# A change to a kernel

A Trainium2 kernel in raw Bass. Each change is traced through the code before it is run; then its result is given, and at the end why.

## The inputs

The reference program's inputs, by name, type and shape:

~~~text
L0_attn_x: float32 [32, 512, 256]
L0_attn_decay_logit: float32 [256]
L0_attn_W: float32 [256, 256]
L0_attn_b: float32 [256]
L0_attn_conv_w: float32 [256, 1, 5]
L0_attn_conv_b: float32 [256]
L0_ffn_Wp1: float32 [256, 128]
L0_ffn_bp1: float32 [128]
L0_ffn_Wp2: float32 [128, 8]
L0_ffn_bp2: float32 [8]
L0_ffn_W1: float32 [8, 256, 512]
L0_ffn_b1: float32 [8, 512]
L0_ffn_W2: float32 [8, 512, 256]
L0_ffn_b2: float32 [8, 256]
L0_ffn_Wo: float32 [256, 256]
L0_ffn_bo: float32 [256]
L0_c: float32 [32, 256]
L0_wmod: float32 [256, 1536]
~~~

## The kernel

This version passes the check below. Parts that the changes do not touch are left out, as marked.

~~~python
import concourse.bass as bass
from concourse import mybir
from contextlib import ExitStack
def adaln_attention_ffn_kernel(nc, x, decay_logit, W, b, conv_w, conv_b, Wp1, bp1, Wp2, bp2,
                               W1, b1, W2, b2, Wo, bo, c_in, wmod, out):
    f32 = mybir.dt.float32
    f32r = mybir.dt.float32r
    u32 = mybir.dt.uint32
    ALU = mybir.AluOpType
    ACT = mybir.ActivationFunctionType
    P = 128
    B, T, D = x.shape
    E, _, F = W1.shape
    NAV = Wp1.shape[1]
    TAPS = conv_w.shape[2]
    PAD = (TAPS - 1) // 2
    TT = T // P
    DC = D // P
    FC = F // P
    TPB = 512 // D
    HB = TT // TPB
    NX = 6
    NMOD = 6 * D // 512
    EPS = 1e-5
    OUT_SCALE = 0.3
    GATE_MIN = 0.25
    SA, CA, GA, SB, CB, GB = (DC * n for n in range(6))
    GAB = 6 * DC
    MODS = 7 * DC
# ... lines 30 to 32 left out
    U_BETA = U_B1 + FC
    UPW = U_BETA + DC
    V_DECAY, V_B, V_CONV, V_BO, V_B1 = 0, DC, 2 * DC, 3 * DC, 4 * DC
    V_B2 = V_B1 + E * FC
    V_BP1 = V_B2 + E * DC
    VECS = V_BP1 + 1
# ... lines 39 to 41 left out
    with ExitStack() as ctx:
# ... lines 43 to 46 left out
        def sem(name):
            return ctx.enter_context(nc.semaphore(name))
        ident = sb("ident", [P, P])
        ident_r = sb("ident_r", [P, P], f32r)
        vec_rows = sb("vec_rows", [VECS, P])
        vecs = sb("vecs", [P, VECS])
# ... lines 53 to 64 left out
        mods = sb("mods", [P, MODS, B])
# ... lines 66 to 71 left out
        w1_raw = sb("w1_raw", [P, 2, DC, F])
        xr = sb("xr", [P, NX, TT, D])
        st1 = sb("st1", [P, TT, 6])
        mv1 = sb("mv1", [P, TT, 2])
        ve1 = sb("ve1", [P, TT])
        nm1 = sb("nm1", [P, TT])
        rstd1 = sb("rstd1", [P, TT])
        nmr1 = sb("nmr1", [P, TT])
        st2 = sb("st2", [P, TT, 6])
        mv2 = sb("mv2", [P, TT, 2])
        ve2 = sb("ve2", [P, TT])
        nm2 = sb("nm2", [P, TT])
        rstd2 = sb("rstd2", [P, TT])
        nmr2 = sb("nmr2", [P, TT])
        xn = sb("xn", [P, TT, D])
        h = sb("h", [P, DC, T + 2 * PAD])
        S = sb("S", [P, DC, T])
        S_hi = sb("S_hi", [P, DC, T], f32r)
        S_lo = sb("S_lo", [P, DC, T], f32r)
        rT = sb("rT", [P, DC, T])
        hid = sb("hid", [P, DC, T])
        hid_hi = sb("hid_hi", [P, 2, DC, T], f32r)
        hid_lo = sb("hid_lo", [P, 2, DC, T], f32r)
        nav = sb("nav", [P, 1])
        top8 = sb("top8", [1, 8])
        sel8 = sb("sel8", [1, 2, 8], u32)
        up_w = sb("up_w", [P, 2, UPW], f32r)
        down_w = sb("down_w", [P, 2, 2, DOWN], f32r)
        gbeta = sb("gbeta", [P, DC])
# ... lines 101 to 119 stand in the diff
        TR = [bank("TR0"), bank("TR1")]
        U = [bank("U0"), bank("U1")]
        Q = [bank("Q0"), bank("Q1")]
        s_vecs = sem("s_vecs")
        s_c = sem("s_c")
        s_w = sem("s_w")
        s_wo = sem("s_wo")
# ... lines 127 to 133 stand in the diff
        s_ident_r = sem("s_ident_r")
        s_cT = sem("s_cT")
        s_vecT = sem("s_vecT")
        s_sigmoid = sem("s_sigmoid")
# ... lines 138 to 142 left out
        s_mod_mm = sem("s_mod_mm")
        s_mod_rows = sem("s_mod_rows")
        s_modT = sem("s_modT")
# ... lines 146 to 148 left out
        s_mix_w = sem("s_mix_w")
# ... lines 150 to 153 left out
        s_w2T_mm = sem("s_w2T_mm")
        s_w2T = sem("s_w2T")
        s_comb = sem("s_comb")
        s_down_hi = sem("s_down_hi")
        s_down_lo = sem("s_down_lo")
        x_loaded = [sem(f"x_loaded{k}") for k in range(NX)]
        stored = [sem("stored0"), sem("stored1")]
        up_loaded = [sem("up_loaded0"), sem("up_loaded1")]
# ... lines 162 to 164 left out
        stats1_ready = sem("stats1_ready")
        rstd1_step = sem("rstd1_step")
        norm1_ready = sem("norm1_ready")
        xn1_ready = sem("xn1_ready")
        t1_done = sem("t1_done")
        h_ready = sem("h_ready")
        S_ready = sem("S_ready")
        S_hi_ready = sem("S_hi_ready")
        S_lo_ready = sem("S_lo_ready")
        mix_done = sem("mix_done")
        conv_step = [sem("conv_step0"), sem("conv_step1")]
        conv_done = sem("conv_done")
        r1_ready = sem("r1_ready")
        t2_done = sem("t2_done")
# ... lines 179 to 181 left out
        stats2_ready = sem("stats2_ready")
        rstd2_step = sem("rstd2_step")
        norm2_ready = sem("norm2_ready")
        xn2_ready = sem("xn2_ready")
        t3_done = sem("t3_done")
        hid_ready = sem("hid_ready")
        hid_hi_ready = sem("hid_hi_ready")
        hid_lo_ready = sem("hid_lo_ready")
        r_nav = sem("r_nav")
        nav_ready = sem("nav_ready")
        r_logits = sem("r_logits")
        top_ready = sem("top_ready")
        sel_ready = sem("sel_ready")
        up_done = sem("up_done")
# ... lines 196 to 198 left out
        gbeta_ready = sem("gbeta_ready")
        down_step = sem("down_step")
        down_done = sem("down_done")
        oT_ready = sem("oT_ready")
        t4_done = sem("t4_done")
# ... lines 204 to 215 stand in the diff
            if v > 0:
                eng.wait_ge(s, v)
        def row(r):
            return 0 <= r < B
        def col(n, r):
            return mods[:, n, r:r + 1]
        def g_taken(eng, i, f):
            if f < FC - 1:
                wait(eng, down_step, (FC - 1) * (i - 1) + f + 1 if i else 0)
            else:
                wait(eng, down_done, DC * i)
        block = ctx.enter_context(nc.Block())
        @block.sync
        def _(sp):
            def load_x(r):
# ... lines 231 to 239 stand in the diff
            def rows(v, n):
                return vec_rows[v:v + n, :]
            for dst, src in [(rows(V_DECAY, DC), decay_logit.rearrange("(r p) -> r p", p=P)),
                             (rows(V_B, DC), b.rearrange("(r p) -> r p", p=P)),
                             (rows(V_CONV, DC), conv_b.rearrange("(r p) -> r p", p=P)),
                             (rows(V_BO, DC), bo.rearrange("(r p) -> r p", p=P)),
                             (rows(V_B1, E * FC), b1.rearrange("e (r p) -> (e r) p", p=P)),
                             (rows(V_B2, E * DC), b2.rearrange("e (r p) -> (e r) p", p=P)),
# ... lines 248 to 292 stand in the diff
                wait(sp, down_done, DC * (r - 1))
# ... lines 294 to 299 stand in the diff
                if row(i - 1):
                    for k in range(HB):
# ... lines 302 to 318 stand in the diff
        def _(pool):
            nc.gpsimd.memset(ident[:, :], 0.0).then_inc(s_const, 1)
            nc.gpsimd.memset(minus_half[:, :], -0.5).then_inc(s_const, 1)
            nc.gpsimd.memset(h[:, :, :], 0.0).then_inc(s_const, 1)
            pool.wait_ge(s_const, 3)
            nc.gpsimd.affine_select(out=ident[:, :], in_=ident[:, :], compare_op=ALU.not_equal, fill=1.0,
                                    base=0, pattern=[[-1, P]], channel_multiplier=1).then_inc(s_const, 1)
            def norm(r, stats_ready, used, nm, ve, rstd, nmr, step, ready):
                pool.wait_ge(stats_ready, r + 1)
                wait(pool, used, TT * r)
                nc.gpsimd.tensor_tensor(rstd[:, :], ve[:, :], minus_half[:, :], ALU.pow).then_inc(step, 1)
                pool.wait_ge(step, r + 1)
                nc.gpsimd.tensor_tensor(nmr[:, :], nm[:, :], rstd[:, :], ALU.mult).then_inc(ready, 1)
            def w1_lo(e):
                pool.wait_ge(s_w1_hi, e + 1)
                room = split_room(e)
                nc.gpsimd.tensor_tensor(room[:, UP:2 * UP], w1_raw[:, e % 2].rearrange("p c f -> p (c f)"),
                                        room[:, 0:UP].bitcast(f32), ALU.subtract).then_inc(s_w1_lo, 1)
            def g_low(i, f):
                n = FC * i + f
# ... lines 339 to 356 stand in the diff
                    for c in range(DC):
# ... lines 358 to 395 stand in the diff
                wait(act, s_split_out[e % 4], 16 * (e // 4))
                nc.scalar.copy(split_room(e)[:, 0:UP], w1_raw[:, e % 2].rearrange("p c f -> p (c f)")).then_inc(s_w1_hi, 1)
            def w2T_copy(e):
                act.wait_ge(s_w2T_mm, e + 1)
                wait(act, s_comb, 2 * (e - 1))
                if e == 6:
# ... lines 402 to 407 stand in the diff
                for k in range(2):
                    act.wait_ge(s_comb, 2 * e + k + 1)
                    nc.scalar.activation(down_tab[:, e, 0, k * 512:(k + 1) * 512], Q[k][:, :], ACT.Copy,
                                         scale=OUT_SCALE).then_inc(s_down_hi, 1)
            def gelu(i, f):
                n = FC * i + f
                act.wait_ge(up_done, n + 1)
                wait(act, g_lo_ready, n - 1)
                nc.scalar.activation(g[:, f % 2], U[f % 2][:, :], ACT.Gelu,
                                     bias=up_w[:, i % 2, U_B1 + f:U_B1 + f + 1].bitcast(f32)).then_inc(gelu_out, 1)
            def g_high(i, f):
                n = FC * i + f
                act.wait_ge(gelu_out, n + 1)
# ... lines 421 to 457 stand in the diff
                    act.wait_ge(s_fresh, 1)
# ... lines 459 to 464 stand in the diff
                    r = i + 3
                    if r == 0:
                        act.wait_ge(s_const, 4)
                        act.wait_ge(s_mods, 1)
                    for c in range(DC):
                        act.wait_ge(t1_done, DC * r + c + 1)
                        wait(act, conv_done, DC * (r - 1) + c + 1)
# ... lines 472 to 487 stand in the diff
                    for c in range(DC):
# ... lines 489 to 516 stand in the diff
            dve.wait_ge(s_sigmoid, DC)
            for c in range(DC):
                nc.vector.tensor_tensor(silu_cT[:, c], sigmoid_cT[:, c], U[0][:, c * B:(c + 1) * B], ALU.mult).then_inc(s_silu, 1)
            dve.wait_ge(s_vecT, 1)
            nc.vector.tensor_copy(vecs[:, :], U[1][:, 0:VECS]).then_inc(s_vec_cols, 1)
            dve.wait_ge(s_const, 4)
            nc.vector.tensor_copy(ident_r[:, :], ident[:, :]).then_inc(s_ident_r, 1)
            dve.wait_ge(s_vec_cols, 1)
            nc.vector.tensor_tensor(bias_bc[:, :], vecs[:, V_B:V_B + DC], vecs[:, V_CONV:V_CONV + DC], ALU.add).then_inc(s_dve, 1)
            dve.wait_ge(s_keep, 1)
            nc.vector.tensor_scalar(fresh[:, :], keep[:, :], -1.0, 1.0, ALU.mult, ALU.add).then_inc(s_fresh, 1)
            def stats1(r):
                dve.wait_ge(x_loaded[r % NX], 16 * (r // NX + 1))
                for j in range(TT):
                    nc.vector.bn_stats(st1[:, j], xr[:, r % NX, j]).then_inc(st1_step, 1)
                wait(dve, norm1_ready, r)
                dve.wait_ge(st1_step, TT * (r + 1))
                for j in range(TT):
                    ins = nc.vector.bn_aggr(mv1[:, j], st1[:, j])
                ins.then_inc(aggr1, 1)
                dve.wait_ge(aggr1, r + 1)
                nc.vector.tensor_scalar_mul(nm1[:, :], mv1[:, :, 0], -1.0)
                nc.vector.tensor_scalar_add(ve1[:, :], mv1[:, :, 1], EPS).then_inc(stats1_ready, 1)
            def mods_setup():
                dve.wait_ge(s_modT, 1)
                view = Q[1][:, 0:6 * DC * B].rearrange("p (m r) -> p m r", r=B)
                nc.vector.tensor_copy(mods[:, SA:SA + DC], view[:, SA:SA + DC])
# ... lines 544 to 564 left out
            def expert(e):
                for k in range(2):
                    dve.wait_ge(s_down_hi, 2 * e + k + 1)
                    nc.vector.scalar_tensor_tensor(out=down_tab[:, e, 1, k * 512:(k + 1) * 512], in0=Q[k][:, :], scalar=OUT_SCALE,
                                                   in1=down_tab[:, e, 0, k * 512:(k + 1) * 512].bitcast(f32),
                                                   op0=ALU.mult, op1=ALU.subtract).then_inc(s_down_lo, 1)
            def conv(r, first, last):
                for k, c in CONV_ORDER[first:last]:
                    if k == 0:
                        dve.wait_ge(mix_done, DC * r + c + 1)
                    else:
                        dve.wait_ge(conv_step[c], (TAPS - 1) * r + k)
                    ins = nc.vector.scalar_tensor_tensor(out=Y[c][:, :], in0=h[:, c, k:k + T], scalar=taps[:, c, k:k + 1],
                                                         in1=Y[c][:, :], op0=ALU.mult, op1=ALU.add)
                    ins.then_inc(conv_step[c] if k < TAPS - 1 else conv_done, 1)
            def residual1(r):
                for k in range(HB):
                    ts = slice(k * TPB, (k + 1) * TPB)
                    dve.wait_ge(t2_done, HB * r + k + 1)
                    nc.vector.tensor_tensor(xr[:, r % NX, ts], xr[:, r % NX, ts], TR[k][:, :].rearrange("p (t d) -> p t d", d=D),
                                            ALU.add).then_inc(x1_ready, 1)
                    dve.wait_ge(x1_ready, HB * r + k + 1)
                    for j in range(k * TPB, (k + 1) * TPB):
                        nc.vector.bn_stats(st2[:, j], xr[:, r % NX, j]).then_inc(st2_step, 1)
                wait(dve, norm2_ready, r)
                dve.wait_ge(st2_step, TT * (r + 1))
                for j in range(TT):
                    ins = nc.vector.bn_aggr(mv2[:, j], st2[:, j])
                ins.then_inc(aggr2, 1)
                dve.wait_ge(aggr2, r + 1)
# ... lines 595 to 604 stand in the diff
                                                 0.0, ALU.mult, ALU.add).then_inc(S_ready, 1)
                    dve.wait_ge(S_ready, DC * r + c + 1)
                    nc.vector.tensor_copy(S_hi[:, c], S[:, c]).then_inc(S_hi_ready, 1)
            def slot(i):
                if row(i + 2):
# ... lines 610 to 628 stand in the diff
                    dve.wait_ge(s_betaT, 1)
                    for c in range(DC):
                        nc.vector.tensor_scalar(beta3[:, :, c], Y[1][:, c * E:(c + 1) * E], vecs[:, V_BO + c:V_BO + c + 1], OUT_SCALE,
                                                ALU.add, ALU.mult).then_inc(s_beta3, 1)
                    dve.wait_ge(s_mixT, DC)
# ... lines 634 to 670 stand in the diff
            for c in range(DC):
                ins = nc.tensor.transpose(U[0][:, c * B:(c + 1) * B], c_nat[:, c * P:(c + 1) * P], ident[0:B, 0:B])
            ins.then_inc(s_cT, 1)
            pe.wait_ge(s_vecs, VECS_LOADED)
            nc.tensor.transpose(U[1][:, 0:VECS], vec_rows[:, :], ident[0:VECS, 0:VECS]).then_inc(s_vecT, 1)
            pe.wait_ge(s_silu, DC)
            pe.wait_ge(s_vec_cols, 1)
            pe.wait_ge(s_wmod, 16 * DC * NMOD)
            for n in range(NMOD):
                for c in range(DC):
                    ins = mm((Y[0], Y[1], Q[0])[n][0:B, :], silu_cT[:, c], wmod_sb[c][n], start=(c == 0), stop=(c == DC - 1))
                ins.then_inc(s_mod_mm, 1)
            w2_transposes(0)
            pe.wait_ge(s_mod_rows, 1)
            pe.wait_ge(s_w, 16)
            for d in range(DC):
                for e in range(DC):
                    ins = nc.tensor.transpose(Y[0][:, d * D + e * P:d * D + (e + 1) * P], w_nat[:, e, d * P:(d + 1) * P], ident[:, :])
            ins.then_inc(s_wT, 1)
            for m in range(6 * DC):
                n, at = m * P // 512, m * P % 512
                pe.wait_ge(s_mod_rows, n + 1)
                ins = nc.tensor.transpose(Q[1][:, m * B:(m + 1) * B], mod_rows[n][:, at:at + P], ident[0:B, 0:B])
            ins.then_inc(s_modT, 1)
            pe.wait_ge(s_wo, 16)
            b2_view = vecs[:, V_B2:V_B2 + E * DC].rearrange("p (e c) -> p e c", c=DC)
# ... lines 697 to 700 left out
            def expert(e):
                if e + 1 < E:
                    w2_transposes(e + 1)
                pe.wait_ge(s_w2T, DC * (e + 1))
                for k in range(2):
                    if e == 0:
                        pe.wait_ge(s_mod_rows, NMOD)
                        pe.wait_ge(s_mods, 1)
                    wait(pe, s_down_lo, 2 * (e - 1) + k + 1 if e else 0)
                    for f in range(FC // 2):
                        fk = k * FC // 2 + f
                        for c in range(DC):
                            ins = mm(Q[k][:, f * D:(f + 1) * D], w2T(e)[:, c, fk * P:(fk + 1) * P], wo[:, c],
                                     start=(c == 0), stop=(c == DC - 1))
                    ins.then_inc(s_comb, 1)
# ... lines 716 to 730 left out
            def up(i, f):
                par, n = i % 2, FC * i + f
                if f == 0:
                    pe.wait_ge(up_loaded[par], 16 * (i // 2 + 1))
                    pe.wait_ge(hid_lo_ready, DC * (i + 1))
                    if i == 0:
                        pe.wait_ge(s_w2T, DC * E)
                wait(pe, gelu_out, n - 1)
                for c in range(DC):
                    w = c * F + f * P
                    mm(U[f % 2][:, :], up_w[:, par, UP + w:UP + w + P], hid_hi[:, par, c], start=(c == 0), stop=False)
                    mm(U[f % 2][:, :], up_w[:, par, w:w + P], hid_hi[:, par, c], start=False, stop=False)
                    ins = mm(U[f % 2][:, :], up_w[:, par, w:w + P], hid_lo[:, par, c], start=False, stop=(c == DC - 1))
                ins.then_inc(up_done, 1)
            def down_hid(i):
                par = i % 2
                wait(pe, o_ready, HB * i)
                if i == 0:
                    pe.wait_ge(s_down_lo, 2 * E)
                    pe.wait_ge(s_ident_r, 1)
                for c in range(DC):
                    mm(Q[c][:, :], ident_r[:, :], hid_lo[:, par, c], start=True, stop=False)
                    mm(Q[c][:, :], ident_r[:, :], hid_hi[:, par, c], start=False, stop=False)
            def down(i, f):
                par, n = i % 2, FC * i + f
                if f == 0:
                    pe.wait_ge(down_loaded[par], 16 * (i // 2 + 1))
                pe.wait_ge(g_hi_ready, n + 1)
                for c in range(DC):
                    w = f * D + c * P
                    mm(Q[c][:, :], down_w[:, par, 1, w:w + P], g_hi[:, f], start=False, stop=False)
                    mm(Q[c][:, :], down_w[:, par, 0, w:w + P], g_hi[:, f], start=False, stop=False)
                pe.wait_ge(g_lo_ready, n + 1)
                for c in range(DC):
                    w = f * D + c * P
                    ins = mm(Q[c][:, :], down_w[:, par, 0, w:w + P], g_lo[:, f], start=False, stop=(f == FC - 1))
                    if f == FC - 1:
                        ins.then_inc(down_done, 1)
                if f < FC - 1:
                    ins.then_inc(down_step, 1)
            def to_tokens(dst, src, done):
                for k in range(HB):
                    for t in range(TPB):
                        j = k * TPB + t
# ... lines 775 to 781 stand in the diff
                            pe.wait_ge(ready, TT * r + j + 1)
                        ins = nc.tensor.transpose(TR[c][:, j * P:(j + 1) * P], xn[:, j, c * P:(c + 1) * P], ident[:, :])
                    ins.then_inc(done, 1)
# ... lines 785 to 790 stand in the diff
                        pe.wait_ge(s_small, SMALL_LOADED)
                    pe.wait_ge(hid_ready, DC * (r + 1))
                    for c in range(DC):
# ... lines 794 to 814 stand in the diff
                    down(i, 1)
# ... lines 816 to 838 stand in the diff
        'L0_ffn_Wo', 'L0_ffn_bo', 'L0_c', 'L0_wmod']
_OUTS = [((32, 512, 256), 'float32')]
def kernel(**inputs):
# ... lines 842 to 858 left out
~~~

## The check

Each version is built for the chip and then run in the instruction-level simulator with its race detector on. The run must end, and the outputs must be finite and agree with the reference within bounds. A version can fail by a data race, a semaphore race, a deadlock, NaN or inf, wrong values, a read of memory that it has not written, or a refusal by the build. The simulator fills memory that was never written with NaN and refuses most reads of bytes that still belong to an earlier tile. The race detector takes semaphore waits and drains, with what follows from them, as order. Queue order serves between TensorE's matmuls and transposes, except in the row-tile case below; on another engine it does not order a compute instruction's write after an earlier compute instruction's read, whatever the distance. It also counts as data races, when nothing orders them, two engines on one PSUM bank and 32-partition quadrant, reads included; two matmuls from different row tiles of one tiling mode into one bank and quadrant; and two Pool instructions in which different Q7 cores both read or both write the same 16 partitions, the cores being counted from each operand's start partition. A wait on an engine's compute instruction covers its earlier compute instructions. Most reads of SBUF or PSUM bytes last written under another tensor's name are refused, padding included.

## Change 1, to the kernel above

~~~diff
--- before.py
+++ after.py
@@ -101,19 +101,22 @@
         g = sb("g", [P, 2, T])
         g_hi = sb("g_hi", [P, FC, T], f32r)
         g_lo = sb("g_lo", [P, FC, T], f32r)
-        w_nat = S[:, :, 0:D]
-        mixT = S[:, :, D:2 * D]
+        xn1 = S[:, :, :].rearrange("p c t -> p (c t)").rearrange("p (j d) -> p j d", d=D)
+        w_nat = xn[:, 0:DC]
+        mixT = xn[:, DC:2 * DC]
         def flat(n):
             return xr[:, n].rearrange("p t d -> p (t d)")
         wmod_sb = [[hid[:, 0], hid[:, 1], g[:, 0]], [g[:, 1], flat(5)[:, 0:512], flat(5)[:, 512:1024]]]
         mod_rows = [rT[0:B, 0], rT[0:B, 1], flat(2)[0:B, 0:512]]
-        w2_nat = [flat(4).rearrange("p (f d) -> p f d", d=D), flat(5).rearrange("p (f d) -> p f d", d=D)]
-        w2T_even = flat(3).rearrange("p (c f) -> p c f", f=F)
-        w2T_odd = g[:, :, :]
+        W2_AT = (3, 4, 5, 3, 4, 5, 4, 5)
+        def w2_nat(e):
+            return flat(W2_AT[e]).rearrange("p (f d) -> p f d", d=D)
+        def w2_nth(e):
+            return W2_AT[:e + 1].count(W2_AT[e])
         def w2T(e):
             if e % 2:
-                return w2T_odd
-            return w2T_even if e < 6 else w1_raw[:, 0]
+                return g[:, :, :]
+            return hid[:, :, :] if e < 6 else w1_raw[:, 0]
         def split_room(e):
             return up_w[:, e % 2, 0:2 * UP] if e % 4 < 2 else down_w[:, e % 2].rearrange("p k n -> p (k n)")
         Y = [bank("Y0"), bank("Y1")]
@@ -127,7 +130,7 @@
         s_wmod = sem("s_wmod")
         s_small = sem("s_small")
         s_w1 = [sem("s_w1a"), sem("s_w1b")]
-        s_w2 = [sem("s_w2a"), sem("s_w2b")]
+        s_w2 = {n: sem(f"s_w2_{n}") for n in (3, 4, 5)}
         s_split_out = [sem(f"s_split_out{k}") for k in range(4)]
         s_params = sem("s_params")
         s_const = sem("s_const")
@@ -204,12 +207,11 @@
         o_ready = sem("o_ready")
         VECS_LOADED = 16 * 7
         SMALL_LOADED = 16 * 4
-        CONV_HEAD = 5
-        CONV_MID = 1
+        CONV_HEAD = 4
         FIRST = -3
         CONV_ORDER = sorted(((k, c) for k in range(TAPS) for c in range(DC)), key=lambda kc: DC * kc[0] + (DC + 1) * kc[1])
-        EXPERTS_AT = {(-3, "t1"): (0, 1), (-2, "t1"): (2, 3), (-2, "t2"): (4,),
-                      (-1, "router"): (5,), (-1, "t1"): (6,), (-1, "t2"): (7,)}
+        EXPERTS_AT = {(-3, "t1"): (0, 1), (-2, "mix"): (2,), (-2, "t1"): (3,),
+                      (-1, "mix"): (4, 5), (-1, "t3"): (6,), (-1, "t1"): (7,)}
         def experts_at(i, place):
             return EXPERTS_AT.get((i, place), ())
         def wait(eng, s, v):
@@ -231,9 +233,6 @@
                 sp.dma_start(xr[:, r % NX], tok(x[r])).then_inc(x_loaded[r % NX], 16)
             def load_w1(e):
                 sp.dma_start(w1_raw[:, e % 2], W1[e].rearrange("(c p) f -> p c f", p=P)).then_inc(s_w1[e % 2], 16)
-            def load_w2(e):
-                wait(sp, s_w2T_mm, e - 1)
-                sp.dma_start(w2_nat[e % 2], W2[e].rearrange("(c p) d -> p c d", p=P)).then_inc(s_w2[e % 2], 16)
             def split_out(e):
                 sp.wait_ge(s_w1_lo, e + 1)
                 sp.dma_start(up_table[e, :, 0:2 * UP], split_room(e).bitcast(f32)).then_inc(s_split_out[e % 4], 16)
@@ -248,45 +247,36 @@
                              (rows(V_BP1, 1), bp1.rearrange("(r p) -> r p", p=P))]:
                 sp.dma_start(dst, src).then_inc(s_vecs, 16)
             load_x(0)
+            sp.dma_start(w_nat, W.rearrange("(c p) d -> p c d", p=P)).then_inc(s_w, 16)
             sp.dma_start(wo[:, :, :], Wo.rearrange("(c p) d -> p c d", p=P)).then_inc(s_wo, 16)
-            load_w2(0)
-            sp.dma_start(w_nat, W.rearrange("(c p) d -> p c d", p=P)).then_inc(s_w, 16)
             load_w1(0)
+            load_w1(1)
+            load_x(1)
             sp.dma_start(taps[:, :, :], conv_w.rearrange("(c p) o k -> p c (o k)", p=P)).then_inc(s_small, 16)
             sp.dma_start(wp1[:, :, :], Wp1.rearrange("(c p) n -> p c n", p=P)).then_inc(s_small, 16)
             sp.dma_start(wp2[:, :], Wp2).then_inc(s_small, 16)
             sp.dma_start(bp2_sb[:, :], bp2.rearrange("(o e) -> o e", o=1)).then_inc(s_small, 16)
-            load_w1(1)
-            load_x(1)
-            sp.wait_ge(s_mod_mm, NMOD)
-            load_w2(1)
             sp.wait_ge(s_vec_cols, 1)
             sp.dma_start(up_table.rearrange("e p n -> p e n")[:, :, U_B1:U_BETA],
                          vecs[:, V_B1:V_B1 + E * FC].rearrange("p (e f) -> p e f", f=FC)).then_inc(s_params, 16)
-            sp.wait_ge(s_modT, 1)
-            load_x(2)
             for e in range(E):
                 split_out(e)
                 if e + 2 < E:
                     load_w1(e + 2)
-                if e == 0:
+                if e == 1:
+                    sp.wait_ge(s_modT, 1)
+                    load_x(2)
                     sp.wait_ge(s_beta3, DC)
                     sp.dma_start(up_table.rearrange("e p n -> p e n")[:, :, U_BETA:UPW], beta3[:, :, :]).then_inc(s_params, 16)
-                if e in (1, 2, 3):
-                    load_w2(e + 1)
                 if e == 5:
-                    load_w2(5)
-            load_w2(6)
-            sp.wait_ge(s_comb, 2 * 5)
-            load_x(3)
-            load_w2(7)
+                    sp.wait_ge(s_w2T_mm, 4)
+                    load_x(3)
             def fetch(r):
                 par, half = r % 2, r // 2
                 if r == 0:
                     for k in range(4):
                         sp.wait_ge(s_split_out[k], 32)
                     sp.wait_ge(s_params, 32)
-                    sp.wait_ge(s_down_lo, 2 * E)
                 wait(sp, up_done, FC * (r - 1))
                 wait(sp, gelu_out, FC * (r - 1))
                 wait(sp, gbeta_ready, r - 1)
@@ -294,6 +284,8 @@
                 sp.wait_ge(sel_ready, r + 1)
                 e = sp.value_load(sel8[0:1, par, 0:1], min_val=0, max_val=E - 1)
                 sp.dma_start(up_w[:, par].bitcast(f32), up_table[bass.ds(e, 1)].rearrange("o p n -> p (o n)")).then_inc(up_loaded[par], 16)
+                if r == 0:
+                    sp.wait_ge(s_down_lo, 2 * E)
                 sp.dma_start(down_w[:, par].rearrange("p k n -> p (k n)").bitcast(f32),
                              down_tab[:, bass.ds(e, 1)].rearrange("p o k n -> p (o k n)").bitcast(f32)).then_inc(down_loaded[par], 16)
             for i in range(-1, B + 1):
@@ -302,17 +294,15 @@
                         sp.wait_ge(o_ready, HB * (i - 1) + k + 1)
                         ts = slice(k * TPB, (k + 1) * TPB)
                         sp.dma_start(tok(out[i - 1])[:, ts], xr[:, (i - 1) % NX, ts]).then_inc(stored[(i - 1) % 2], 16)
-                if row(i + 1):
-                    fetch(i + 1)
                 if row(i + 5):
                     r = i + 5
-                    if r == 4:
-                        sp.wait_ge(s_w2T_mm, 7)
-                    elif r == 5:
-                        sp.wait_ge(s_w2T_mm, 8)
+                    if r < NX:
+                        sp.wait_ge(s_w2T_mm, r + 3)
                     else:
                         sp.wait_ge(stored[(r - NX) % 2], 16 * HB * ((r - NX) // 2 + 1))
                     load_x(r)
+                if row(i + 1):
+                    fetch(i + 1)
             for q in stored:
                 sp.wait_ge(q, 16 * HB * B // 2)
         @block.gpsimd
@@ -339,18 +329,26 @@
                 g_taken(pool, i, f)
                 pool.wait_ge(g_hi_ready, n + 1)
                 nc.gpsimd.tensor_tensor(g_lo[:, f], g[:, f % 2], g_hi[:, f].bitcast(f32), ALU.subtract).then_inc(g_lo_ready, 1)
+            def norm1(r):
+                norm(r, stats1_ready, xn1_ready, nm1, ve1, rstd1, nmr1, rstd1_step, norm1_ready)
+            def s_low(r, c):
+                wait(pool, mix_done, DC * r)
+                pool.wait_ge(S_hi_ready, DC * r + c + 1)
+                nc.gpsimd.tensor_tensor(S_lo[:, c], S[:, c], S_hi[:, c].bitcast(f32), ALU.subtract).then_inc(S_lo_ready, 1)
             def slot(i):
-                if row(i + 3):
-                    norm(i + 3, stats1_ready, xn1_ready, nm1, ve1, rstd1, nmr1, rstd1_step, norm1_ready)
+                if row(i + 1):
+                    norm(i + 1, stats2_ready, xn2_ready, nm2, ve2, rstd2, nmr2, rstd2_step, norm2_ready)
                 if i == -3:
-                    for e in range(4):
-                        w1_lo(e)
-                if i == -2:
-                    for e in range(4, E):
-                        w1_lo(e)
+                    w1_lo(0)
+                    w1_lo(1)
+                    w1_lo(2)
                 if row(i):
                     g_low(i, 0)
                     g_low(i, 1)
+                    wait(pool, oT_ready, DC * i)
+                    pool.wait_ge(up_loaded[i % 2], 16 * (i // 2 + 1))
+                    nc.gpsimd.tensor_tensor(gbeta[:, :], up_w[:, i % 2, U_BETA:UPW].bitcast(f32), mods[:, GB:GB + DC, i],
+                                            ALU.mult).then_inc(gbeta_ready, 1)
                 if row(i + 1):
                     r = i + 1
                     wait(pool, up_done, FC * (r - 1))
@@ -358,38 +356,46 @@
                         pool.wait_ge(hid_hi_ready, DC * r + c + 1)
                         nc.gpsimd.tensor_tensor(hid_lo[:, r % 2, c], hid[:, c], hid_hi[:, r % 2, c].bitcast(f32),
                                                 ALU.subtract).then_inc(hid_lo_ready, 1)
-                if row(i):
-                    wait(pool, oT_ready, DC * i)
-                    pool.wait_ge(up_loaded[i % 2], 16 * (i // 2 + 1))
-                    nc.gpsimd.tensor_tensor(gbeta[:, :], up_w[:, i % 2, U_BETA:UPW].bitcast(f32), mods[:, GB:GB + DC, i],
-                                            ALU.mult).then_inc(gbeta_ready, 1)
+                if row(i + 4):
+                    norm1(i + 4)
+                if i == -2:
+                    w1_lo(5)
+                    w1_lo(6)
+                if row(i):
                     g_low(i, 2)
+                if row(i + 3):
+                    s_low(i + 3, 0)
+                if row(i):
                     g_low(i, 3)
-                if row(i + 2):
-                    norm(i + 2, stats2_ready, xn2_ready, nm2, ve2, rstd2, nmr2, rstd2_step, norm2_ready)
                 if row(i + 3):
-                    r = i + 3
-                    wait(pool, mix_done, DC * r)
-                    for c in range(DC):
-                        pool.wait_ge(S_hi_ready, DC * r + c + 1)
-                        nc.gpsimd.tensor_tensor(S_lo[:, c], S[:, c], S_hi[:, c].bitcast(f32), ALU.subtract).then_inc(S_lo_ready, 1)
-            for i in range(FIRST, B):
+                    s_low(i + 3, 1)
+                if i == -3:
+                    w1_lo(3)
+                    w1_lo(4)
+                if i == -2:
+                    w1_lo(7)
+            norm1(0)
+            for i in range(FIRST, B + 1):
                 slot(i)
         @block.scalar
         def _(act):
+            def load_w2(e):
+                act.dma_start(w2_nat(e), W2[e].rearrange("(c p) d -> p c d", p=P)).then_inc(s_w2[W2_AT[e]], 16)
             act.dma_start(c_nat[:, :], c_in).then_inc(s_c, 16)
             for n in range(NMOD):
                 for c in range(DC):
                     act.dma_start(wmod_sb[c][n], wmod[c * P:(c + 1) * P, n * 512:(n + 1) * 512]).then_inc(s_wmod, 16)
+            load_w2(0)
+            load_w2(1)
             act.wait_ge(s_cT, 1)
             for c in range(DC):
                 nc.scalar.activation(sigmoid_cT[:, c], U[0][:, c * B:(c + 1) * B], ACT.Sigmoid).then_inc(s_sigmoid, 1)
             act.wait_ge(s_vec_cols, 1)
             nc.scalar.activation(keep[:, :], vecs[:, V_DECAY:V_DECAY + DC], ACT.Sigmoid).then_inc(s_keep, 1)
-            def normalise(r, rstd, nmr, norm_ready, ready):
+            def normalise(r, to, rstd, nmr, norm_ready, ready):
                 act.wait_ge(norm_ready, r + 1)
                 for j in range(TT):
-                    nc.scalar.activation(xn[:, j], xr[:, r % NX, j], ACT.Identity, bias=nmr[:, j:j + 1],
+                    nc.scalar.activation(to[:, j], xr[:, r % NX, j], ACT.Identity, bias=nmr[:, j:j + 1],
                                          scale=rstd[:, j:j + 1]).then_inc(ready, 1)
             def w1_hi(e):
                 act.wait_ge(s_w1[e % 2], 16 * (e // 2 + 1))
@@ -402,6 +408,9 @@
                     act.wait_ge(s_w1_lo, 7)
                 for c in range(DC):
                     nc.scalar.copy(w2T(e)[:, c], U[c][:, :]).then_inc(s_w2T, 1)
+                nxt = [n for n in range(max(e + 1, 3), E) if W2_AT[n] == W2_AT[e]]
+                if nxt and e != 3:
+                    load_w2(nxt[0])
             def expert(e):
                 if e + 1 < E:
                     w2T_copy(e + 1)
@@ -421,37 +430,24 @@
                 g_taken(act, i, f)
                 nc.scalar.copy(g_hi[:, f], g[:, f % 2]).then_inc(g_hi_ready, 1)
             def slot(i):
-                if row(i):
-                    g_high(i, 0)
-                if row(i + 1):
-                    r = i + 1
-                    wait(act, hid_lo_ready, DC * r)
+                if row(i - 1):
+                    r = i - 1
+                    act.wait_ge(t2_done, HB * min(r + 3, B))
+                    act.wait_ge(gbeta_ready, r + 1)
                     for c in range(DC):
-                        act.wait_ge(t3_done, DC * r + c + 1)
-                        nc.scalar.activation(hid[:, c], TR[c][:, :], ACT.Identity, bias=col(SB + c, r),
-                                             scale=col(CB + c, r)).then_inc(hid_ready, 1)
-                if row(i):
-                    gelu(i, 1)
-                    g_high(i, 1)
-                if row(i + 1):
-                    r = i + 1
-                    act.wait_ge(r_nav, r + 1)
-                    nc.scalar.activation(nav[:, :], TR[0][:, 0:1], ACT.Gelu, bias=vecs[:, V_BP1:V_BP1 + 1]).then_inc(nav_ready, 1)
-                    wait(act, up_done, FC * (r - 1))
-                    for c in range(DC):
-                        act.wait_ge(hid_ready, DC * r + c + 1)
-                        nc.scalar.copy(hid_hi[:, r % 2, c], hid[:, c]).then_inc(hid_hi_ready, 1)
-                for e in experts_at(i, "router"):
-                    expert(e)
+                        act.wait_ge(down_done, DC * r + c + 1)
+                        nc.scalar.activation(rT[:, c], Q[c][:, :], ACT.Identity, bias=gbeta[:, c:c + 1],
+                                             scale=col(GB + c, r)).then_inc(oT_ready, 1)
                 if row(i + 3):
                     r = i + 3
-                    wait(act, t3_done, DC * (r - 1))
-                    normalise(r, rstd1, nmr1, norm1_ready, xn1_ready)
+                    wait(act, S_lo_ready, DC * r)
+                    normalise(r, xn1, rstd1, nmr1, norm1_ready, xn1_ready)
                 if i == -3:
                     w1_hi(0)
                     for n in range(NMOD):
                         act.wait_ge(s_mod_mm, n + 1)
                         nc.scalar.copy(mod_rows[n], (Y[0], Y[1], Q[0])[n][0:B, :]).then_inc(s_mod_rows, 1)
+                    load_w2(2)
                     w1_hi(1)
                     w2T_copy(0)
                     act.wait_ge(s_wT, 1)
@@ -459,6 +455,42 @@
                     for c in range(DC):
                         nc.scalar.activation(mixT[:, c], Y[0][:, c * D:(c + 1) * D], ACT.Copy,
                                              scale=fresh[:, c:c + 1]).then_inc(s_mixT, 1)
+                    w1_hi(2)
+                mix_experts = experts_at(i, "mix")
+                for e in mix_experts[:1]:
+                    expert(e)
+                if i == -2:
+                    w1_hi(5)
+                if row(i + 1):
+                    r = i + 1
+                    if r == 0:
+                        act.wait_ge(s_mix_w, 2)
+                    wait(act, t3_done, DC * r)
+                    normalise(r, xn, rstd2, nmr2, norm2_ready, xn2_ready)
+                for e in mix_experts[1:]:
+                    expert(e)
+                if row(i):
+                    gelu(i, 0)
+                    g_high(i, 0)
+                    gelu(i, 1)
+                    g_high(i, 1)
+                if row(i + 1):
+                    r = i + 1
+                    wait(act, hid_lo_ready, DC * r)
+                    for c in range(DC):
+                        act.wait_ge(t3_done, DC * r + c + 1)
+                        nc.scalar.activation(hid[:, c], TR[c][:, :], ACT.Identity, bias=col(SB + c, r),
+                                             scale=col(CB + c, r)).then_inc(hid_ready, 1)
+                    wait(act, up_done, FC * (r - 1))
+                    for c in range(DC):
+                        act.wait_ge(hid_ready, DC * r + c + 1)
+                        nc.scalar.copy(hid_hi[:, r % 2, c], hid[:, c]).then_inc(hid_hi_ready, 1)
+                for e in experts_at(i, "t3"):
+                    expert(e)
+                if row(i + 1):
+                    r = i + 1
+                    act.wait_ge(r_nav, r + 1)
+                    nc.scalar.activation(nav[:, :], TR[0][:, 0:1], ACT.Gelu, bias=vecs[:, V_BP1:V_BP1 + 1]).then_inc(nav_ready, 1)
                 if row(i):
                     gelu(i, 2)
                 if row(i + 3):
@@ -472,16 +504,17 @@
                         nc.scalar.activation(h[:, c, PAD:PAD + T], TR[c][:, :], ACT.Identity, bias=col(SA + c, r),
                                              scale=col(CA + c, r)).then_inc(h_ready, 1)
                 if i == -3:
-                    w1_hi(2)
-                if i == -2:
-                    w1_hi(4)
-                    w1_hi(5)
-                for e in experts_at(i, "t1"):
-                    expert(e)
-                if i == -3:
                     w1_hi(3)
                 if i == -2:
                     w1_hi(6)
+                for e in experts_at(i, "t1"):
+                    expert(e)
+                    if i == -3 and e == 0:
+                        w1_hi(4)
+                if i == -2:
+                    w1_hi(7)
+                if row(i):
+                    g_high(i, 2)
                 if row(i + 2):
                     r = i + 2
                     wait(act, t4_done, HB * (r - 2))
@@ -489,28 +522,10 @@
                         act.wait_ge(conv_done, DC * r + c + 1)
                         nc.scalar.activation(rT[:, c], Y[c][:, :], ACT.Identity, bias=col(GAB + c, r),
                                              scale=col(GA + c, r)).then_inc(r1_ready, 1)
-                if i == -2:
-                    w1_hi(7)
-                if row(i):
-                    g_high(i, 2)
+                if row(i):
                     gelu(i, 3)
                     g_high(i, 3)
-                for e in experts_at(i, "t2"):
-                    expert(e)
-                if row(i):
-                    act.wait_ge(t2_done, HB * min(i + 3, B))
-                    act.wait_ge(gbeta_ready, i + 1)
-                    for c in range(DC):
-                        act.wait_ge(down_done, DC * i + c + 1)
-                        nc.scalar.activation(rT[:, c], Q[c][:, :], ACT.Identity, bias=gbeta[:, c:c + 1],
-                                             scale=col(GB + c, i)).then_inc(oT_ready, 1)
-                if row(i + 1):
-                    gelu(i + 1, 0)
-                if row(i + 2):
-                    r = i + 2
-                    wait(act, t1_done, DC * min(r + 2, B))
-                    normalise(r, rstd2, nmr2, norm2_ready, xn2_ready)
-            for i in range(FIRST, B):
+            for i in range(FIRST, B + 1):
                 slot(i)
         @block.vector
         def _(dve):
@@ -595,10 +610,8 @@
                 nc.vector.tensor_scalar_mul(nm2[:, :], mv2[:, :, 0], -1.0)
                 nc.vector.tensor_scalar_add(ve2[:, :], mv2[:, :, 1], EPS).then_inc(stats2_ready, 1)
             def scan(r):
-                wait(dve, S_lo_ready, DC * r)
                 wait(dve, mix_done, DC * r)
-                if r == 0:
-                    dve.wait_ge(s_mix_w, 2)
+                dve.wait_ge(t1_done, DC * (r + 1))
                 for c in range(DC):
                     dve.wait_ge(h_ready, DC * r + c + 1)
                     nc.vector.tensor_tensor_scan(S[:, c], keep[:, c:c + 1].to_broadcast([P, T]), h[:, c, PAD:PAD + T],
@@ -610,19 +623,16 @@
                     if i == -2:
                         dve.wait_ge(s_small, SMALL_LOADED)
                     conv(i + 2, 0, CONV_HEAD)
-                if row(i + 1):
-                    r = i + 1
-                    dve.wait_ge(r_logits, r + 1)
-                    nc.vector.max(top8[:, :], TR[0][0:1, 8:8 + E]).then_inc(top_ready, 1)
+                if row(i - 1):
+                    r = i - 1
+                    for k in range(HB):
+                        ts = slice(k * TPB, (k + 1) * TPB)
+                        dve.wait_ge(t4_done, HB * r + k + 1)
+                        nc.vector.tensor_tensor(xr[:, r % NX, ts], xr[:, r % NX, ts], Q[k][:, :].rearrange("p (t d) -> p t d", d=D),
+                                                ALU.add).then_inc(o_ready, 1)
                 if row(i + 2):
-                    conv(i + 2, CONV_HEAD, CONV_HEAD + CONV_MID)
-                if row(i + 1):
-                    r = i + 1
-                    dve.wait_ge(top_ready, r + 1)
-                    nc.vector.max_index(sel8[:, r % 2], top8[:, :], TR[0][0:1, 8:8 + E]).then_inc(sel_ready, 1)
-                if row(i + 2):
-                    conv(i + 2, CONV_HEAD + CONV_MID, TAPS * DC)
-                for e in experts_at(i, "router"):
+                    conv(i + 2, CONV_HEAD, TAPS * DC)
+                for e in experts_at(i, "mix"):
                     expert(e)
                 if i == -3:
                     mods_setup()
@@ -634,37 +644,34 @@
                     nc.vector.tensor_copy(mix_w[:, 0], mixT).then_inc(s_mix_w, 1)
                     dve.wait_ge(s_mix_w, 1)
                     nc.vector.tensor_tensor(mix_w[:, 1], mixT, mix_w[:, 0].bitcast(f32), ALU.subtract).then_inc(s_mix_w, 1)
-                    scan(0)
-                for e in experts_at(i, "t1")[:1]:
-                    expert(e)
                 if row(i + 4):
                     stats1(i + 4)
-                for e in experts_at(i, "t1")[1:]:
+                for e in experts_at(i, "t3"):
+                    expert(e)
+                if row(i + 1):
+                    r = i + 1
+                    dve.wait_ge(r_logits, r + 1)
+                    nc.vector.max(top8[:, :], TR[0][0:1, 8:8 + E]).then_inc(top_ready, 1)
+                    dve.wait_ge(top_ready, r + 1)
+                    nc.vector.max_index(sel8[:, r % 2], top8[:, :], TR[0][0:1, 8:8 + E]).then_inc(sel_ready, 1)
+                if row(i + 3):
+                    scan(i + 3)
+                for e in experts_at(i, "t1"):
                     expert(e)
                 if row(i + 2):
                     residual1(i + 2)
-                for e in experts_at(i, "t2"):
-                    expert(e)
-                if row(i + 3) and i > -3:
-                    scan(i + 3)
-                if row(i):
-                    for k in range(HB):
-                        ts = slice(k * TPB, (k + 1) * TPB)
-                        dve.wait_ge(t4_done, HB * i + k + 1)
-                        nc.vector.tensor_tensor(xr[:, i % NX, ts], xr[:, i % NX, ts], Q[k][:, :].rearrange("p (t d) -> p t d", d=D),
-                                                ALU.add).then_inc(o_ready, 1)
             stats1(0)
-            for i in range(FIRST, B):
+            for i in range(FIRST, B + 1):
                 slot(i)
         @block.tensor
         def _(pe):
             mm = nc.tensor.matmul
             def w2_transposes(e):
-                pe.wait_ge(s_w2[e % 2], 16 * (e // 2 + 1))
+                pe.wait_ge(s_w2[W2_AT[e]], 16 * w2_nth(e))
                 wait(pe, s_w2T, DC * e)
                 for c in range(DC):
                     for f in range(FC):
-                        ins = nc.tensor.transpose(U[c][:, f * P:(f + 1) * P], w2_nat[e % 2][:, f, c * P:(c + 1) * P], ident[:, :])
+                        ins = nc.tensor.transpose(U[c][:, f * P:(f + 1) * P], w2_nat(e)[:, f, c * P:(c + 1) * P], ident[:, :])
                 ins.then_inc(s_w2T_mm, 1)
             pe.wait_ge(s_const, 4)
             pe.wait_ge(s_c, 16)
@@ -775,7 +782,7 @@
                         for c in range(DC):
                             ins = nc.tensor.transpose(dst[k][:, t * D + c * P:t * D + (c + 1) * P], src[:, c, j * P:(j + 1) * P], ident[:, :])
                     ins.then_inc(done, 1)
-            def to_channels(r, ready, done):
+            def to_channels(r, xn, ready, done):
                 for c in range(DC):
                     for j in range(TT):
                         if c == 0:
@@ -785,6 +792,21 @@
             def slot(i):
                 if row(i + 2):
                     mix(i + 2)
+                for e in experts_at(i, "mix"):
+                    expert(e)
+                if row(i - 1):
+                    pe.wait_ge(oT_ready, DC * i)
+                    to_tokens(Q, rT, t4_done)
+                if row(i):
+                    up(i, 0)
+                    up(i, 1)
+                if row(i + 1):
+                    to_channels(i + 1, xn, xn2_ready, t3_done)
+                for e in experts_at(i, "t3"):
+                    expert(e)
+                if row(i):
+                    down_hid(i)
+                    down(i, 0)
                 if row(i + 1):
                     r = i + 1
                     if r == 0:
@@ -794,21 +816,16 @@
                         ins = mm(TR[0][:, 0:1], wp1[:, c], hid[:, c, T - 1:T], start=(c == 0), stop=(c == DC - 1))
                     ins.then_inc(r_nav, 1)
                 if row(i):
-                    down_hid(i)
+                    up(i, 2)
                 if row(i + 1):
                     r = i + 1
                     pe.wait_ge(nav_ready, r + 1)
                     mm(TR[0][0:1, 8:8 + E], nav[:, :], wp2[:, :], start=True, stop=False)
                     mm(TR[0][0:1, 8:8 + E], ident[0:1, 0:1], bp2_sb[:, :], start=False, stop=True).then_inc(r_logits, 1)
-                for e in experts_at(i, "router"):
-                    expert(e)
-                if row(i):
-                    down(i, 0)
-                    up(i, 2)
                 if row(i + 3):
                     r = i + 3
                     wait(pe, sel_ready, r - 1)
-                    to_channels(r, xn1_ready, t1_done)
+                    to_channels(r, xn1, xn1_ready, t1_done)
                 for e in experts_at(i, "t1"):
                     expert(e)
                 if row(i):
@@ -816,23 +833,14 @@
                     up(i, 3)
                 if row(i + 2):
                     r = i + 2
+                    wait(pe, sel_ready, r)
                     pe.wait_ge(h_ready, DC * min(r + 2, B))
                     pe.wait_ge(r1_ready, DC * (r + 1))
                     to_tokens(TR, rT, t2_done)
-                for e in experts_at(i, "t2"):
-                    expert(e)
                 if row(i):
                     down(i, 2)
                     down(i, 3)
-                if row(i + 1):
-                    up(i + 1, 0)
-                    up(i + 1, 1)
-                if row(i):
-                    pe.wait_ge(oT_ready, DC * (i + 1))
-                    to_tokens(Q, rT, t4_done)
-                if row(i + 2):
-                    to_channels(i + 2, xn2_ready, t3_done)
-            for i in range(FIRST, B):
+            for i in range(FIRST, B + 1):
                 slot(i)
 _INS = ['L0_attn_x', 'L0_attn_decay_logit', 'L0_attn_W', 'L0_attn_b', 'L0_attn_conv_w', 'L0_attn_conv_b',
         'L0_ffn_Wp1', 'L0_ffn_bp1', 'L0_ffn_Wp2', 'L0_ffn_bp2', 'L0_ffn_W1', 'L0_ffn_b1', 'L0_ffn_W2', 'L0_ffn_b2',
~~~

### Trace

1. Hunks in order.
- xn1 becomes a view of S; w_nat and mixT move to xn; W2 staging uses xr slots 3, 4, 5; even w2T moves to hid.
- s_w2 becomes three semaphores; CONV_HEAD is 4; the expert places move.
- SP: load order; load_x(3), x(4), x(5) guards; the s_down_lo wait moves behind the up_w fetch; load_x goes before fetch.
- Pool: norm2 first, norm1(i+4), s_low split, w1_lo spread.
- ACT: issues the W2 DMAs; oT of row i-1 opens the slot; xn2 in slot i is row i+1.
- DVE: scan waits change; o residual is row i-1.
- PE: to_tokens(Q) is row i-1; up(i,0) and up(i,1) move into slot i; all loops end at B.

2. Sizes: B=32, T=512, D=256, so DC=2, TT=4, HB=2, FC=4, E=8, NMOD=3. S is [128,2,512], and xn1 is the same 1024 floats as [128,4,256]. The name stays S, so a changed tensor name does not arise.

3. Can xn1 collide with S? ACT waits `S_lo_ready, DC * r` before row r. The S_lo op follows S_hi_ready, so row r-1 has both readers finished. Row 0 needs none. scan(r) waits `t1_done, DC * (r + 1)`, after PE has read all of xn1, and `mix_done, DC * r` for S_hi. The removed S_lo wait is implied through xn1_ready and t1_done. s_low waits mix_done before S_lo is overwritten. Closed by those three waits.

4. scan(0) lost `s_mix_w, 2`. mixT no longer shares S; the first xn write, row 0 at i=-1, has `act.wait_ge(s_mix_w, 2)`. The mix body is left out, but both mix_w writes precede scan on DVE, and a wait on S_hi_ready or a later result covers them.

5. W2 slots. W2_AT=(3,4,5,3,4,5,4,5). Loads 0 and 1 hit unused slots. Load 2 hits slot 5, which holds wmod; ACT has waited s_mod_mm to 3 first. w2T_copy(0) waits s_w2T_mm 1, then loads 3; copy 1 loads 4; copy 2 loads 5; copy 4 loads 6; copy 5 loads 7. Copies 3, 6 and 7 load nothing. PE waits 16*w2_nth: expert 6 is the third user of slot 4, 48; expert 7 the third of slot 5, 48. Each reload follows PE's wait on its predecessor, so no semaphore carries two loads in flight. The Trainium skill's DMA page says two DMAs sharing one semaphore can let a wait pass early; here the loads are serial.

6. Rows over staging. Slot 3's users are 0 and 3: x(3) waits s_w2T_mm 4. Slot 4's last is 6: x(4) waits 7. Slot 5's last is 7: x(5) waits 8. x(2) waits s_modT, the last read of mod_rows[2].

7. hid as w2T for 0, 2, 4. wmod reads finish before w2_transposes(0) on PE, and copy 0 waits for that. Copies 2 and 4 wait s_comb 2 and 6, covering experts 0 and 2. Does row 0's hid write hit expert 4? ACT waits t3_done; PE issues experts 4 and 5 before to_channels, so the wait covers them. Copy 6 into w1_raw[0] waits s_w1_lo 7. Copy 7 into g waits s_comb 12; gelu(0,0) waits on up_done, issued after expert 7.

8. TR. t3 of row i+1 needs xn2_ready, which follows residual1 of that row, the last TR reader. t1 waits `sel_ready, r - 1` = i+2, the router of row i+1. t2 now adds `sel_ready, r`, needed at the tail when t1 is absent, and h_ready DC*min(r+2,B). At i=-2, t1 of row 1 waits for xn1_ready from normalise(1), later than h(0) on ACT. The banks close.

9. Q and rT. Slot i: oT row i-1 waits t2_done through row i+1, the last reader of r1 in rT. r1 of row i+2 waits `t4_done, HB * (r - 2)`, rows through i-1. to_tokens(Q) waits oT_ready DC*i, both banks read; down_hid(i) waits o_ready HB*i. At i=32, oT waits min(34,32)=32 rows, to_tokens waits 64, and SP stores row 31.

10. U and g. up n waits gelu_out n-1, so U[f%2]'s prior reader is done; up(0,0) also waits s_w2T 16. gelu n waits g_lo_ready n-1, and g_lo waits g_hi_ready, so both readers of g are covered. The last down_hid read of hid_lo precedes up(i,2), hence the up_done wait still covers it.

11. Deadlock at start? ACT at -3: normalise(0) is fed by pool's norm1(0); w1_hi(0..2) need loads 0..2, and load 2 needs w1_lo(0). SP stops at e=1 on s_modT and s_beta3, neither needing w1_hi(3) or w1_hi(4). Its load_w1(3) is issued before that stop. w1_hi(4) needs load 4, after split_out(2) and w1_lo(2), which pool runs early. Pool's norm1(1) needs stats1(1), after mixT; ACT's w1_hi(2) follows mixT with load 2 already released. Then scan(0) needs t1 and h, and w1_lo(3), w1_lo(4) follow.

12. At -2: normalise(1) has norm1_ready 2 and S_lo_ready 2 from slot -3. norm1(2) waits stats1(2), behind conv(0) and expert 2; ACT runs expert 2 before w1_hi(5). Load 5 needs w1_lo(3), already past. w1_lo(6) needs w1_hi(6), after h(1) and needing split_out(4). w1_hi(7) needs split_out(5), therefore w1_lo(5). SP then waits s_w2T_mm 4, met in expert 2. No cycle appears.

13. At -1: experts 4 and 5 match PE, ACT and DVE orders; normalise of row 0 between them needs norm2(0), first on pool, from residual1(0) of slot -2. SP reaches fetch(0) after s_w2T_mm 7 in expert 5. sel_ready 1 comes after expert 6, and s_down_lo 16 from expert 7; neither needs SP. x(5) waits for 8, already met.

14. Middle, i=10: SP stores row 9, loads x(15) into slot 3 after that store, then fetches row 11. Row 9's o_ready precedes sel of row 11 on DVE. Pool: g_low 0, 1; gbeta(10) waits oT of row 9, first on ACT; up_loaded(10) came from SP's i=9. oT(9) uses gbeta(9), from slot 9. g_low 2 waits g_high 2 after h(13); that needs t1, released by sel of row 11, from nav, all before g_high 2 on each engine. s_low(13,0) needs scan(13), which needs neither t2 nor g_low 3. down 3 follows t2 on PE, and t2 needs only r1. No cycle.

15. norm1(i+4) waits xn1_ready TT*(i+4), rows through i+3 in the same ACT slot; stats1(i+4) waits norm1_ready from the slot before. residual1(i+2) waits norm2_ready i+2, from pool's first op of this slot. The vectors rstd, nmr, nm and ve are not overwritten early.

16. Fetch row 0: up_w needs split_out 32 on all four rooms and s_params; down_tab still waits s_down_lo. CONV_HEAD only cuts one ordered list, with conv_step waits unchanged. No new operand reaches PSUM from Pool or DMA.

17. No fault found. The riskiest access is xn1 over S, closed by `wait(act, S_lo_ready, DC * r)` and scan's t1_done wait. The remaining doubt lies in long schedules and the left-out mix lines. The forecast is a pass.

Verdict before the run: it passes the check (chance of passing: 84 in 100).

### Result

The version passed the check. It also gave the right result on a Trainium2 chip.

## Why change 1 passed

A near version failed with a data race:

~~~text
PsumBankConflict: PSUM bank conflict (core 0): PE WRITE(TR0) and the earlier DVE READ(TR0) both use PSUM bank 2, partitions 0-31, and nothing orders them: the earlier instruction is DVE instruction #1299 and engine PE is only synchronized with DVE instructions through #1297.
Prior Instruction I-6767 : DVE MaxIndex wait:S[top_ready]>=31 out=[dt.uint32@sel8_set:[[16, 1], [1, 8]]] in=[dt.float32@top8_set:[[8, 1], [1, 8]], dt.float32@TR0_set+8:[[512, 1], [1, 8]]]  update:S[sel_ready]++1
[cut]
~~~

From that version to this one:

~~~diff
--- before.py
+++ after.py
@@ -834,4 +834,5 @@
                 if row(i + 2):
                     r = i + 2
+                    wait(pe, sel_ready, r)
                     pe.wait_ge(h_ready, DC * min(r + 2, B))
                     pe.wait_ge(r1_ready, DC * (r + 1))
~~~

The weak place is PSUM bank TR0 in slot i=29. There `row(i + 3)` is row 32 and absent, so `wait(pe, sel_ready, r - 1)` before the t1 transposes no longer runs. The next PE write to TR0 after the router is then t2 of row 31, `to_tokens(TR, rT, t2_done)`. The added `wait(pe, sel_ready, r)` waits there for 31, which covers the router of row 30.

The near version lacks that one line. Its message names the reader: a MaxIndex waiting `top_ready` >= 31, hence r=30 and i=29. The PE instruction is not named; it is likely the first TR0 transpose of row 31's t2. PE's other waits there do not help: `h_ready` is capped at 64, and `r1_ready` follows `conv_done`, which DVE now finishes before `max` and `max_index`.

The kernel before the change needed no such wait. Its DVE ran `max_index` before the last conv part, so `r1_ready` carried the order to PE. Moving the router behind conv removed that.

The rule, from the check and the PSUM skill page, is that two engines on one bank and 32-partition quadrant must be ordered, reads included. In slots up to 28, t1's wait already supplies `sel_ready` i+2, the same value.

The trace in hindsight. The forecast was right, and step 8 decided it: it says `sel_ready, r` is "needed at the tail when t1 is absent", which is slot 29.

Step 14 is false in "t2 needs only r1": at i=10, t2 of row 12 also waits `sel_ready` 12 and `h_ready` 28. Both are produced without t2 of that slot, so its no-cycle finding stands. Step 8 is false where "t2 now adds" also takes in `h_ready`; that line is unchanged.

Step 17 called xn1 over S the riskiest access; the near run shows TR0's tail as a place where one line decides. Step 4 rested partly on the left-out mix lines. The pass settles that doubt and the long-schedule doubt for the simulator; the chip run gave the right result.

To carry over. When a reader of a PSUM bank is moved later on its engine, check which waits carried its order to the bank's next writer, and run the last trips, where a row guard can drop the stage that held the substitute wait.
